# A change to a kernel

A Trainium2 kernel in raw Bass. Each change is traced through the code before it is run; then its result is given, and at the end why.

## The inputs

From the reference program:

~~~python
kernel_name = 'mk_gnn_resnorm_d2_gnn_r8_3ee653'
~~~

The reference program's inputs, by name, type and shape:

~~~text
x: float32 [6250, 64]
src: int32 [200000]
dst: int32 [200000]
edge_type_32: int32 [200000]
edge_weight: float32 [200000]
L0_gnn_weight: float32 [4, 64, 64]
L0_gnn_w_comp: float32 [32, 4]
L0_gnn_bias: float32 [64]
L1_gnn_W: float32 [64, 64]
L1_gnn_b: float32 [64]
~~~

## The kernel

This version passes the check below. Parts that the changes do not touch are left out, as marked.

~~~python
import concourse.bass as bass
from concourse import mybir
from contextlib import ExitStack
N = 6250
E = 200000
D = 64
R = 32
B = 4
P = 128
CH = 8
U = 3
WIN = 44
CHUNKS = -(-E // P)
ITERS = CHUNKS // (CH * U)
TAIL = CHUNKS - ITERS * CH * U
GROUPS = ITERS * U + 1
BLOCKS = -(-CHUNKS // P)
LEFT = CHUNKS - (BLOCKS - 1) * P
TURN = 4
TURNS = -(-BLOCKS // TURN)
STEPS = (ITERS + 1) * U
TILES = -(-N // P)
WB = 107
DEG_WIN = 2 * P
NPAD = TILES * P + max(WIN, WB)
BATCH = 7
BATCHES = TILES // BATCH
HALF = B // 2
EXTRA = -(-N // WIN)
DENSE = U * CH
QUAD = 4
QUADS = CH // QUAD
QUARTERS = U * QUADS
DENSE_CHUNKS = ITERS * DENSE
SPREAD = 7
LANE = P // QUAD
LEAST = 91
BLK = TILES * WB
# ... lines 39 to 44 left out
TURNED_AT = (11, 20, 29, 39, 48, 57)
# ... lines 46 to 53 left out
OPEN = (8, 18, 27, 36, 46, 55)
# ... lines 55 to 58 left out
BANKS = 4
# ... lines 60 to 73 left out
        last = max([e for e in QUOTA if TURNED_AT[e] + 2 <= i], default=0)
# ... lines 75 to 82 left out
    rest = []
# ... lines 84 to 88 left out
UNITS = [unit for step in range(ITERS * U) for unit in VISITS[step]] + LEFT_OVER + REST
BEGUN = [sum(len(VISITS[m]) for m in range(n)) for n in range(ITERS * U + 1)]
# ... lines 91 to 115 left out
LAST = N - (TILES - 1) * P
def gnn_two_layers(nc, x, src, dst, etype, eweight, w0, w_comp, bias0, w1, bias1, out):
    f32 = mybir.dt.float32
    i32 = mybir.dt.int32
# ... lines 120 to 123 left out
    AX = mybir.AxisListType
    table = nc.dram_tensor("x1_table", (TILES * P, D), f32, kind="Internal").ap()
# ... lines 126 to 128 left out
    SRC, DST, TYPE, WEIGHT = range(4)
    COLUMN = {SRC: 0, DST: 1, WEIGHT: 2}
    ctx = ExitStack()
    with ctx:
# ... lines 133 to 136 left out
        def sem(name):
            return ctx.enter_context(nc.semaphore(name))
        ident = sb("ident", [P, P])
        ones = sb("ones", [P, P + 1])
# ... lines 141 to 149 left out
        worst = sb("worst", [P, 2])
        last_offsets = sb("last_offsets", [1, ITERS])
        edges = sb("edges", [P, 3, CHUNKS])
        sources, dests, weights = (edges[:, COLUMN[a], :] for a in (SRC, DST, WEIGHT))
# ... lines 154 to 170 left out
        deg_iota = ones[:, 1:P + 1].bitcast(f16)
# ... lines 172 to 193 left out
        dst_by_group = setup_words(2 * P * CH).bitcast(i32).rearrange("p (h e) -> p h e", h=2)
        key_iota_f = setup_words(2 * KEYS).rearrange("p (v t) -> p v t", t=2)
        key_pairs = setup_words(KEYS).bitcast(f16).rearrange("p (v t) -> p v t", t=2)
        diag = setup_words(4 * P).rearrange("p (d e) -> p d e", d=4)
# ... lines 198 to 204 left out
        first_lanes = setup_words(2 * CH * LANE).rearrange("p (h c l) -> p h c l", h=2, l=LANE)
        first_nodes = setup_words(2 * CH * SPREAD).rearrange("p (h c w) -> p h c w", h=2, w=SPREAD)
# ... lines 207 to 216 left out
        base = first_room[0:1, key_words_at[3] + CHUNKS:key_words_at[3] + CHUNKS + GROUPS]
# ... lines 218 to 220 left out
        not_early = sb("not_early", [1, 1])
        early_flag = sb("early_flag", [1, 1], i32)
        bounds = sb("bounds", [1, 5])
        zero = sb("zero", [P, 1])
# ... lines 225 to 232 left out
        x_nodes = sb("x_nodes", [P, TILES, D])
        room = sb("room", [P, 2 * BLK])
        edge_rows = room[:, 0:3 * BLOCKS * P].rearrange("p (a t e) -> p a t e", a=3, t=BLOCKS)
        blocks_out = room[:, :].rearrange("p (b h w) -> p b h w", b=2, h=TILES)
        h_nodes = room[:, 0:TILES * D].rearrange("p (t f) -> p t f", f=D)
        partials = sb("partials", [P, 2, WB])
        acc_room = sb("acc_room", [P, HALF * NPAD])
        acc0 = acc_room[:, 0:HALF * NPAD].rearrange("p (b n) -> p b n", b=HALF)
# ... lines 241 to 266 left out
        std = sb("std", [P, BATCH])
# ... lines 268 to 272 left out
        turn_ps = [types_ps, coefs_ps]
# ... lines 274 to 285 left out
        node_ps = pb("node_ps", [P, 512])
# ... lines 287 to 289 left out
        window_ps, parts_ps = sums_ps[0], sums_ps[1]
        y_ps = [window_ps, parts_ps]
        deg_keys_ps = sums_ps[2]
        x_loaded = sem("x_loaded")
        params_loaded = sem("params_loaded")
        dst_loaded = sem("dst_loaded")
        consts_ready = sem("consts_ready")
        pool_step = sem("pool_step")
        params_zeroed = sem("params_zeroed")
        diag_ready = sem("diag_ready")
        bases_spread = sem("bases_spread")
        passes_ready = sem("passes_ready")
        start_step = sem("start_step")
        bases_read = sem("bases_read")
        base_ready = sem("base_ready")
        base_again = sem("base_again")
        rows_loaded = {a: sem(f"rows_loaded{a}") for a in (SRC, DST, WEIGHT)}
        rows_are_float = {a: sem(f"rows_are_float{a}") for a in (SRC, DST)}
        types_loaded = [sem(f"types_loaded{r}") for r in range(2)]
        type_step = sem("type_step")
# ... lines 310 to 315 stand in the diff
        idx_ready = sem("idx_ready")
        gathers_begun = sem("gathers_begun")
        counts_reset = sem("counts_reset")
# ... lines 319 to 342 left out
        early_step = sem("early_step")
        early_ready = sem("early_ready")
# ... lines 345 to 351 left out
        firsts_ready = sem("firsts_ready")
        row_counted = sem("row_counted")
        rows_known = sem("rows_known")
        keys_spread = sem("keys_spread")
        window_keys_ready = sem("window_keys_ready")
        chunks_local = sem("chunks_local")
# ... lines 358 to 390 left out
        deg_iota_ready = sem("deg_iota_ready")
        degs_summed = sem("degs_summed")
        degs_taken = sem("degs_taken")
        y_stored = sem("y_stored")
# ... lines 395 to 409 left out
        START_ITERS = [(i0, min(i0 + 512 // DENSE, ITERS)) for i0 in range(0, ITERS, 512 // DENSE)]
        START_BANKS = [dense_ps[0][:, :], node_ps[:, :], parts_ps[:, :], window_ps[:, 400:512]]
        def slot_is_free(step):
            return step + FREE - (U - 1)
        def load_passes(engine):
            engine.wait_ge(passes_ready, 1)
            return engine.value_load(n_passes[0:1, 0:1], min_val=1, max_val=EXTRA + 1)
        def load_early(engine):
            engine.wait_ge(early_ready, 1)
            return engine.value_load(early_flag[0:1, 0:1], min_val=0, max_val=1)
        def turned_before(h):
# ... lines 421 to 439 stand in the diff
                load_rows(sp, a)
            sp.wait_ge(params_zeroed, 2)
            for j in range(4):
                sp.dma_start(wc_blocks[R * j:R * j + R, j, 0:B], w_comp[:, :]).then_inc(params_loaded, 16)
            for h in range(2):
                sp.dma_start(w0_sb[D * h:D * h + D, :, :], w0[HALF * h:HALF * h + HALF].rearrange("b i o -> i b o")).then_inc(params_loaded, 16)
            sp.dma_start(w1_deg[0:D, 0:D], w1[:, :]).then_inc(params_loaded, 16)
            for h in range(2):
                sp.dma_start(w1_twice[D * h:D * h + D, :], w1[:, :]).then_inc(params_loaded, 16)
# ... lines 449 to 455 stand in the diff
            passes = load_passes(sp)
            early = load_early(sp)
            whole_types = etype[0:ITERS * U * CH * P].rearrange("(i q c e) -> i q c e", q=QUARTERS, c=4, e=P)
            last_types = etype[ITERS * U * CH * P:CHUNKS * P].rearrange("(c e) -> c e", e=P)
# ... lines 460 to 469 left out
            def store_block(b, h):
                done = tiles_done(h)
                sp.wait_ge(chunk_copied, b * DENSE + DENSE + FREE_BANKS)
                sp.dma_start(block_table[bass.ds(b * P, P), done * WB:BLK],
                             blocks_out[:, h % 2, done:TILES, :].rearrange("p h w -> p (h w)")).then_inc(blocks_stored[h % 2], 16)
# ... lines 475 to 492 left out
            with sp.If(early == 1):
# ... lines 494 to 510 left out
                at = BEGUN[-1] + n_early_slots
# ... lines 512 to 516 left out
            with sp.If(early == 0):
                with sp.Fori(0, passes) as k:
                    for i in range(2):
                        load_types(k, i, i)
                    with sp.Fori(0, ITERS // 2 - 1) as m:
                        for r in range(2):
                            load_types(k, m * 2 + (r + 2), r)
                    load_types(k, ITERS - 1, 0)
                    load_last_types(k, 1)
                sp.sem_inc(room_free, 1)
# ... lines 527 to 534 stand in the diff
            nc.gpsimd.memset(ident[:, :], 0.0).then_inc(pool_step, 1)
            pool.wait_ge(pool_step, 2)
            nc.gpsimd.affine_select(out=ident[:, :], in_=ident[:, :], compare_op=ALU.not_equal, fill=1.0, base=0,
                                    pattern=[[-1, P]], channel_multiplier=1).then_inc(consts_ready, 1)
            nc.gpsimd.iota(node_of_deg[:, :], pattern=[[0, 1]], base=0, channel_multiplier=1,
                           allow_small_or_imprecise_dtypes=True).then_inc(row_counted, 1)
            nc.gpsimd.iota(window_row[:, :, :], pattern=[[0, B], [1, WIN]], base=1, channel_multiplier=0,
                           allow_small_or_imprecise_dtypes=True).then_inc(row_counted, 1)
            nc.gpsimd.iota(places[:, 0, 0, :, :], pattern=[[SPREAD, B], [0, WIN]], base=0, channel_multiplier=0,
                           allow_small_or_imprecise_dtypes=True).then_inc(row_counted, 1)
            nc.gpsimd.iota(type_steps, pattern=[[0, 4], [1, R]], base=0, channel_multiplier=0,
                           allow_small_or_imprecise_dtypes=True).then_inc(consts_ready, 1)
            nc.gpsimd.iota(win_iota_sb[:, :], pattern=[[1, WIN]], base=0, channel_multiplier=0,
                           allow_small_or_imprecise_dtypes=True).then_inc(consts_ready, 1)
            nc.gpsimd.iota(win_steps, pattern=[[WIN, EXTRA]], base=WIN, channel_multiplier=0,
                           allow_small_or_imprecise_dtypes=True).then_inc(consts_ready, 1)
# ... lines 551 to 561 stand in the diff
                for j in range(chunks):
# ... lines 563 to 568 stand in the diff
                pool.sem_inc(gathers_begun, 1)
                pool.inc_swdge_sem(rows_gathered, PER_PASS, mode="sub")
# ... lines 571 to 583 stand in the diff
            with pool.Fori(0, passes) as k:
                gather_all(0, k)
            early = load_early(pool)
            def preset(b):
                ts = tiles_of(b)
                pool.wait_ge(x1_normed, b + 1)
                nc.gpsimd.tensor_tensor(h_nodes[:, ts, :], x_nodes[:, ts, :], bias1_bc[:, :].unsqueeze(1).to_broadcast([P, BATCH, D]),
# ... lines 591 to 610 left out
        def _(act):
            load_rows(act, SRC)
            edge = P * CH
            act.dma_start(next_first[:, 0, :], dst[edge:edge + P * edge].rearrange("(g e) -> g e", e=edge)[:, 0:4]).then_inc(nexts_loaded, 16)
            last = GROUPS - 2 - P
            act.dma_start(next_first[0:last, 1, :],
                          dst[(P + 1) * edge:(P + 1 + last) * edge].rearrange("(g e) -> g e", e=edge)[:, 0:4]).then_inc(nexts_loaded, 16)
            act.dma_start(next_first[last:last + 1, 1, 0:1],
# ... lines 619 to 640 stand in the diff
                act.wait_ge(rows_read, step + 1 + FREE)
                act.wait_ge(group_summed, step - 1 + FREE)
                nc.scalar.copy(parts[:, q, :, :], parts_ps[:, 0:QUADS * D].rearrange("p (k f) -> p k f", f=D)).then_inc(part_copied, count)
            def take_root(layer, b):
                act.wait_ge(var_ready, layer * BATCHES + b + 1)
                nc.scalar.activation(std[:, :], var_eps[:, :], ACT.Sqrt).then_inc(std_ready, 1)
# ... lines 647 to 650 left out
            def store_x1(b):
                act.wait_ge(x1_normed, b + 1)
                act.dma_start(table[b * BATCH * P:(b + 1) * BATCH * P, :].rearrange("(t p) f -> p t f", p=P),
                              x_nodes[:, tiles_of(b), :]).then_inc(x1_stored, 16)
            def clear_upper(b):
                act.wait_ge(nodes_out, b + 1)
                cols = slice(b * BATCH * P, (b + 1) * BATCH * P)
                nc.scalar.copy(acc1[D:P, cols], zero[D:P, 0:1].to_broadcast([P - D, BATCH * P])).then_inc(upper_cleared, 1)
            def copy_self(b, part, bank):
                t0, t1 = ((0, 4), (4, BATCH))[part]
# ... lines 661 to 692 left out
            with act.If(early == 1):
                def index(i, s):
                    index_group(rows_read, i * U + s, i * U + s, s, CH, 1)
# ... lines 696 to 709 left out
                for i in range(FIRST_REGULAR, ITERS):
                    turned = TURNED_AT.index(i - 1) if i - 1 in TURNED_AT else None
# ... lines 712 to 750 left out
            with act.If(early == 0):
# ... lines 752 to 765 left out
                with act.Fori(0, passes) as k:
                    step0 = (k + passes) * STEPS
# ... lines 768 to 777 left out
        def _(pe):
            pe.sem_inc(group_summed, FREE)
            pe.sem_inc(rows_read, FREE)
# ... lines 781 to 838 stand in the diff
            early = load_early(pe)
            def look_up_coefs(step, s, chunks, count):
                pe.wait_ge(types_hot, step + 1 + FREE_TYPES)
# ... lines 842 to 913 left out
            def transform(layer, b, bank):
                for t in range(BATCH):
                    cols = slice((b * BATCH + t) * P, (b * BATCH + t + 1) * P)
                    if layer == 0:
                        to = bank[:, t * D:(t + 1) * D]
# ... lines 919 to 923 left out
            def turn_x1(b, part, bank):
                t0, t1 = ((0, 4), (4, BATCH))[part]
# ... lines 926 to 972 left out
            with pe.If(early == 1):
# ... lines 974 to 992 left out
                for i in range(FIRST_REGULAR, ITERS):
                    turns = TURNED_AT.index(i) if i in TURNED_AT else None
                    turned = TURNED_AT.index(i - 1) if i - 1 in TURNED_AT else None
# ... lines 996 to 1054 left out
                bank = dense_ps[len(UNITS) % BANKS]
# ... lines 1056 to 1063 left out
            with pe.If(early == 0):
# ... lines 1065 to 1073 left out
                pe.wait_ge(window_added, passes * STEPS + FREE)
# ... lines 1075 to 1083 left out
                with pe.Fori(0, passes) as k:
# ... lines 1085 to 1087 left out
                    with pe.Fori(0, ITERS) as i:
# ... lines 1089 to 1091 left out
                pe.wait_ge(window_added, passes * 2 * STEPS + FREE)
                for b in range(BATCHES):
                    if b:
                        pe.wait_ge(nodes_read, BATCHES + b)
# ... lines 1096 to 1102 stand in the diff
            dve.wait_ge(params_zeroed, 1)
            for j in range(4):
                nc.vector.memset(wc_blocks[R * j:R * j + R, j, B:B + 1], 1.0)
            nc.vector.memset(deg_columns[:, :], 1.0)
            nc.vector.memset(deg_of_groups[:, :], 0.0)
            nc.vector.memset(zero[:, :], 0.0)
            nc.vector.memset(w1_deg[0:D, D:D + 1], 0.0)
            nc.vector.memset(w1_deg[D:D + 1, 0:D], 0.0)
            nc.vector.memset(w1_deg[D:D + 1, D:D + 1], 1.0).then_inc(params_zeroed, 1)
# ... lines 1112 to 1140 left out
            known_step(nc.vector.scalar_tensor_tensor(node_of_row[:, :], basis_of_row[:, :], -float(LANE), node_of_deg[:, :], ALU.mult, ALU.add))
            whole_parts(basis_of_row[:, :], node_of_row[:, :], SPREAD)
            known_step(nc.vector.scalar_tensor_tensor(node_of_row[:, :], basis_of_row[:, :], -float(SPREAD), node_of_row[:, :], ALU.mult, ALU.add))
            known_step(nc.vector.tensor_scalar(basis_of_row[:, :], basis_of_row[:, :], float(SPREAD), None, ALU.mult))
            row_of = places[:, 0, 0, :, :]
            known_step(nc.vector.tensor_scalar(row_of, row_of, basis_of_row[:, 0:1], None, ALU.is_equal))
            known_step(nc.vector.tensor_tensor(window_row[:, :, :], window_row[:, :, :], row_of, ALU.mult))
            known_step(nc.vector.tensor_scalar(window_row[:, :, :], window_row[:, :, :], -1.0, None, ALU.add))
# ... lines 1149 to 1155 stand in the diff
                nc.vector.tensor_reduce(lo_of[0:n, h, :], of_chunks, AX.X, ALU.min)
                nc.vector.tensor_reduce(hi_of[0:n, h, :], of_chunks, AX.X, ALU.max)
                nc.vector.tensor_copy(first_of[0:n, h, :], of_chunks[:, :, 0]).then_inc(start_step, 1)
            dve.wait_ge(start_step, 3)
            for h in range(2):
                n = P if h == 0 else GROUPS - P
                nc.vector.tensor_reduce(lo[0:n, h:h + 1], lo_of[0:n, h, :], AX.X, ALU.min)
                nc.vector.tensor_reduce(hi[0:n, h:h + 1], hi_of[0:n, h, :], AX.X, ALU.max).then_inc(start_step, 1)
            dve.wait_ge(start_step, 5)
            nc.vector.tensor_tensor(span[:, :], hi[:, :], lo[:, :], ALU.subtract).then_inc(start_step, 1)
            dve.wait_ge(start_step, 6)
            dve.wait_ge(consts_ready, 6)
            for h in range(2):
                nc.vector.tensor_scalar(diag[:, h, :], ident[:, :], lo[:, h:h + 1], None, ALU.mult).then_inc(diag_ready, 1)
                nc.vector.tensor_scalar(diag[:, 2 + h, :], ident[:, :], span[:, h:h + 1], None, ALU.mult).then_inc(diag_ready, 1)
            nc.vector.tensor_copy(first_lanes, first_of[:, :, :].unsqueeze(3).to_broadcast([P, 2, CH, LANE])).then_inc(firsts_ready, 1)
            nc.vector.tensor_copy(first_nodes, first_of[:, :, :].unsqueeze(3).to_broadcast([P, 2, CH, SPREAD])).then_inc(firsts_ready, 1)
# ... lines 1173 to 1210 left out
            whole = GROUPS - 1
# ... lines 1212 to 1219 left out
            nc.vector.tensor_scalar(deg_keys[0:rows, whole:GROUPS], deg_keys_ps[0:rows, whole:GROUPS], node_of_deg[0:rows, 0:1], None,
                                    ALU.add).then_inc(window_keys_ready, 1)
            for b, at in enumerate(TURNED_AT):
                last = nc.vector.tensor_reduce(least_behind[:, b:b + 1], first_base[0:1, (at - 1) * U + 1:GROUPS], AX.X, ALU.min)
            last.then_inc(early_step, 1)
            dve.wait_ge(early_step, 1)
            for b in range(BATCHES - 1):
                nc.vector.tensor_scalar(reached[:, b:b + 1], least_behind[:, b:b + 1], float((b + 1) * BATCH * P), None, ALU.is_lt)
                at = (OPEN[b] - 1) * U
                last = nc.vector.tensor_scalar(reached[:, BATCHES - 1 + b:BATCHES + b], first_base[0:1, at:at + 1],
                                               float((b + 1) * BATCH * P - WB), None, ALU.is_gt)
            last.then_inc(early_step, 1)
            dve.wait_ge(early_step, 2)
            nc.vector.tensor_reduce(not_early[:, :], reached[:, :], AX.X, ALU.add).then_inc(early_step, 1)
            dve.wait_ge(early_step, 3)
# ... lines 1235 to 1270 stand in the diff
            nc.vector.tensor_tensor(wc_rest, wc_blocks[:, :, :], wc_part[0][:, :, :], ALU.subtract).then_inc(wc_step, 1)
            dve.wait_ge(wc_step, 1)
            nc.vector.tensor_copy(wc_part[1][:, :, :], wc_rest).then_inc(wc_ready, 1)
# ... lines 1274 to 1280 stand in the diff
            early = load_early(dve)
            def take_locals():
                nc.vector.tensor_tensor(tail_local[:, :], dests[:, DENSE_CHUNKS:CHUNKS], first_base[:, GROUPS - 1:GROUPS].to_broadcast([P, TAIL]),
                                        ALU.subtract).then_inc(windows_known, 1)
                nc.vector.tensor_copy(base_int[:, :], first_base[0:1, :]).then_inc(windows_known, 1)
                for n, (bank, (i0, i1)) in enumerate(zip(START_BANKS, START_ITERS)):
                    cols = slice(i0 * DENSE, i1 * DENSE)
                    dve.wait_ge(starts_spread, n + 1)
                    nc.vector.tensor_tensor(dests[:, cols], dests[:, cols], bank[:, 0:(i1 - i0) * DENSE], ALU.subtract).then_inc(chunks_local, 1)
                dve.wait_ge(windows_known, 2)
                dve.wait_ge(starts_spread, len(START_ITERS) + 1)
                nc.vector.tensor_tensor(dests[:, DENSE_CHUNKS:CHUNKS], dests[:, DENSE_CHUNKS:CHUNKS], window_ps[:, 508:508 + TAIL],
                                        ALU.subtract).then_inc(chunks_local, 1)
                dve.wait_ge(chunks_local, len(START_ITERS) + 1)
            def take_starts():
                dve.wait_ge(starts_copied, 1)
                nc.vector.tensor_tensor(start_room, starts[0:1, :, :], starts[0:1, :, 0:1].to_broadcast([1, ITERS, DENSE]),
                                        ALU.subtract).then_inc(starts_ready, 1)
                dve.wait_ge(starts_ready, 1)
                nc.vector.tensor_scalar(offsets[:, :, :], start_room, 0.0, float(WB - SPREAD), ALU.max, ALU.min).then_inc(offsets_ready, 1)
            def make_keys(piece):
# ... lines 1302 to 1306 left out
                hi, rest, to_next = key_room[0][:, 0:n, :], key_room[1][:, 0:n, :], key_room[2][:, 0:n, 0:DENSE - 1]
                done = piece * KEY_STEPS
                at = [0]
                def step(instruction):
                    at[0] += 1
                    instruction.then_inc(key_step, 1)
                    dve.wait_ge(key_step, done + at[0])
# ... lines 1314 to 1432 left out
            def first_windows(done):
                whole = (GROUPS - 1) * CH
# ... lines 1435 to 1470 left out
            def end_norm(layer, b):
# ... lines 1472 to 1475 left out
                dve.wait_ge(var_ready, layer * BATCHES + b + 1)
                dve.wait_ge(std_ready, layer * BATCHES + b + 1)
# ... lines 1478 to 1480 left out
                step(nc.vector.scalar_tensor_tensor(rstd[:, :], newton, 1.5, rstd[:, :], ALU.add, ALU.mult), 10)
                if b < BATCHES - 1:
                    step(nc.vector.scalar_tensor_tensor(neg_mean_rstd[:, :], mean[:, :], -1.0, rstd[:, :], ALU.mult, ALU.mult), 11)
                    dve.sem_inc(norm_ready, 1)
                else:
                    step(nc.vector.tensor_tensor(nodes[:, ts, :], nodes[:, ts, :], mean[:, :].unsqueeze(2).to_broadcast([P, BATCH, D]),
                                                 ALU.subtract), 11)
                    nc.vector.tensor_tensor(nodes[:, ts, :], nodes[:, ts, :], rstd[:, :].unsqueeze(2).to_broadcast([P, BATCH, D]),
# ... lines 1489 to 1495 stand in the diff
                ts = tiles_of(b)
                above = acc0[:, 1, b * BATCH * P:b * BATCH * P + BATCH * D].rearrange("p (t f) -> p t f", f=D)
                dve.wait_ge(nodes_out, b + 1)
                nc.vector.tensor_tensor(above, bank[:, 0:BATCH * D].rearrange("p (t f) -> p t f", t=BATCH),
# ... lines 1500 to 1502 left out
                nc.vector.tensor_tensor(x_nodes[:, ts, :], x_nodes[:, ts, :], above, ALU.add).then_inc(x1_step, 1)
                dve.wait_ge(x1_step, 2 * b + 2)
                take_stats(0, b)
            def invert_degs(to, degs, scratch, done):
                nc.vector.tensor_scalar(scratch, degs, 0.0, None, ALU.is_gt)
                nc.vector.tensor_scalar(to, degs, TINY, None, ALU.max).then_inc(deg_step, 1)
                dve.wait_ge(deg_step, done + 1)
                nc.vector.reciprocal(to, to).then_inc(deg_step, 1)
                dve.wait_ge(deg_step, done + 2)
                nc.vector.tensor_tensor(to, to, scratch, ALU.mult).then_inc(deg_step, 1)
                dve.wait_ge(deg_step, done + 3)
            def take_y(b, rows):
                ts = tiles_of(b)
                dve.wait_ge(nodes_out, BATCHES + b + 1)
                nc.vector.tensor_tensor(y_room, rows, inv_deg[:, tiles_of(b)].unsqueeze(2).to_broadcast([P, BATCH, D]), ALU.mult).then_inc(nodes_read, 1)
# ... lines 1518 to 1522 left out
            with dve.If(early == 1):
# ... lines 1524 to 1548 left out
                def find_tiles():
# ... lines 1550 to 1556 left out
                    rows, whole = CH * SPREAD, ITERS * U
# ... lines 1558 to 1753 left out
~~~

## The check

Each version is built for the chip and then run in the instruction-level simulator with its race detector on. The run must end, and the outputs must be finite and agree with the reference within bounds. A version can fail by a data race, a semaphore race, a deadlock, NaN or inf, wrong values, a read of memory that it has not written, or a refusal by the build. The simulator fills memory that was never written with NaN and refuses most reads of bytes that still belong to an earlier tile.

## Change 1, to the kernel above

~~~diff
--- before.py
+++ after.py
@@ -310,6 +310,8 @@
         wc_step = sem("wc_step")
         wc_ready = sem("wc_ready")
         sources_ready = sem("sources_ready")
+        first_rows_loaded = sem("first_rows_loaded")
+        weights_ready = sem("weights_ready")
         acc_zeroed = sem("acc_zeroed")
         rows_turned = sem("rows_turned")
         edges_ready = sem("edges_ready")
@@ -421,19 +423,26 @@
             return sum(at < h for at in TURNED_AT)
         def tiles_of(b):
             return slice(b * BATCH, (b + 1) * BATCH)
+        def even(n):
+            return [(0, n - n % 16), (n - n % 16, n)]
         def load_rows(queue, a):
             to = edge_rows[:, COLUMN[a], :, :] if a == WEIGHT else edge_rows[:, COLUMN[a], :, :].bitcast(i32)
             rows = edge_arrays[a].rearrange("(c e) -> c e", e=P)
             whole = (BLOCKS - 1) * P
-            queue.dma_start(to[:, 0:BLOCKS - 1, :], rows[0:whole, :].rearrange("(t p) e -> p t e", p=P)).then_inc(rows_loaded[a], 16)
+            cuts = (0, TURN, BLOCKS - 1) if a == SRC else (0, BLOCKS - 1)
+            for t0, t1 in zip(cuts, cuts[1:]):
+                loaded = first_rows_loaded if (a, t0) == (SRC, 0) else rows_loaded[a]
+                queue.dma_start(to[:, t0:t1, :], rows[t0 * P:t1 * P, :].rearrange("(t p) e -> p t e", p=P)).then_inc(loaded, 16)
             queue.wait_ge(room_zeroed, 1)
-            queue.dma_start(to[0:LEFT, BLOCKS - 1, :], rows[whole:CHUNKS, :]).then_inc(rows_loaded[a], 16)
+            for p0, p1 in even(LEFT):
+                queue.dma_start(to[p0:p1, BLOCKS - 1, :], rows[whole + p0:whole + p1, :]).then_inc(rows_loaded[a], 16)
         @block.sync
         def _(sp):
             sp.dma_start(dst_by_group[:, 0, :], dst[0:P * P * CH].rearrange("(g e) -> g e", g=P)).then_inc(dst_loaded, 16)
             rest = GROUPS - 1 - P
-            sp.dma_start(dst_by_group[0:rest, 1, :],
-                         dst[P * P * CH:(GROUPS - 1) * P * CH].rearrange("(g e) -> g e", g=rest)).then_inc(dst_loaded, 16)
+            of_rest = dst[P * P * CH:(GROUPS - 1) * P * CH].rearrange("(g e) -> g e", g=rest)
+            for p0, p1 in even(rest):
+                sp.dma_start(dst_by_group[p0:p1, 1, :], of_rest[p0:p1, :]).then_inc(dst_loaded, 16)
             sp.dma_start(dst_by_group[rest:rest + 1, 1, :],
                          dst[(CHUNKS - CH) * P:CHUNKS * P].rearrange("(g e) -> g e", g=1)).then_inc(dst_loaded, 16)
             for a in (DST, WEIGHT):
@@ -449,7 +458,8 @@
             sp.dma_start(bias0_bc[:, :], bias0.rearrange("(a o) -> a o", a=1).to_broadcast([P, D])).then_inc(params_loaded, 16)
             sp.dma_start(bias1_bc[:, :], bias1.rearrange("(a o) -> a o", a=1).to_broadcast([P, D])).then_inc(params_loaded, 16)
             sp.dma_start(x_nodes[:, 0:TILES - 1, :], x[0:(TILES - 1) * P, :].rearrange("(t p) f -> p t f", p=P)).then_inc(x_loaded, 16)
-            sp.dma_start(x_nodes[0:LAST, TILES - 1, :], x[(TILES - 1) * P:N, :]).then_inc(x_loaded, 16)
+            for p0, p1 in even(LAST):
+                sp.dma_start(x_nodes[p0:p1, TILES - 1, :], x[(TILES - 1) * P + p0:(TILES - 1) * P + p1, :]).then_inc(x_loaded, 16)
             for r in range(2):
                 sp.sem_inc(blocks_stored[r], 16)
                 sp.sem_inc(partials_stored[r], 16 * FIRST_PARTIAL[r])
@@ -527,8 +537,9 @@
             sp.wait_ge(y_normed, BATCHES)
             sp.dma_start(out[(BATCHES - 1) * BATCH * P:(TILES - 1) * P, :].rearrange("(t p) f -> p t f", p=P),
                          h_nodes[:, (BATCHES - 1) * BATCH:TILES - 1, :]).then_inc(y_stored, 16)
-            sp.dma_start(out[(TILES - 1) * P:N, :], h_nodes[0:LAST, TILES - 1, :]).then_inc(y_stored, 16)
-            sp.wait_ge(y_stored, 16 * (BATCHES + 1))
+            for p0, p1 in even(LAST):
+                sp.dma_start(out[(TILES - 1) * P + p0:(TILES - 1) * P + p1, :], h_nodes[p0:p1, TILES - 1, :]).then_inc(y_stored, 16)
+            sp.wait_ge(y_stored, 16 * (BATCHES + 2))
         @block.gpsimd
         def _(pool):
             nc.gpsimd.memset(ones[:, 0:P], 1.0).then_inc(pool_step, 1)
@@ -551,11 +562,6 @@
             nc.gpsimd.memset(gathered_rows[:, :, :, D:D + 1], 1.0).then_inc(consts_ready, 1)
             nc.gpsimd.iota(key_iota_f, pattern=[[1, KEYS], [0, 2]], base=0, channel_multiplier=0,
                            allow_small_or_imprecise_dtypes=True).then_inc(consts_ready, 1)
-            nc.gpsimd.memset(acc0[:, :, :], 0.0).then_inc(acc_zeroed, 1)
-            pool.wait_ge(bases_spread, 1)
-            nc.gpsimd.iota(deg_iota, pattern=[[1, DEG_WIN]], base=0, channel_multiplier=0,
-                           allow_small_or_imprecise_dtypes=True).then_inc(deg_iota_ready, 1)
-            passes = load_passes(pool)
             def gather_group(step, s, chunks, rows):
                 pool.wait_ge(idx_ready, step + 1)
                 pool.sem_inc(gathers_begun, 1)
@@ -563,6 +569,12 @@
                     pool.indirect_dma_start(gathered_rows[:, s, j, 0:D], None, rows,
                                             bass.IndirectOffsetOnAxis(ap=idx[:, s, j:j + 1], axis=0)
                                             ).then_inc(rows_gathered[s], 16)
+            for s in range(U):
+                gather_group(s, s, CH, x[:, :])
+            pool.wait_ge(bases_spread, 1)
+            nc.gpsimd.iota(deg_iota, pattern=[[1, DEG_WIN]], base=0, channel_multiplier=0,
+                           allow_small_or_imprecise_dtypes=True).then_inc(deg_iota_ready, 1)
+            passes = load_passes(pool)
             pool.sem_inc(counts_reset, 1)
             def reset_counts(kk):
                 pool.wait_ge(group_summed, kk * STEPS + FREE)
@@ -571,13 +583,17 @@
                 pool.drain().then_inc(counts_reset, 1)
             def gather_all(layer, k):
                 step0 = (k + passes if layer else k) * STEPS
+                rows = table[:, :] if layer else x[:, :]
                 if layer:
                     reset_counts(k + passes)
+                    for s in range(U):
+                        gather_group(step0 + s, s, CH, rows)
                 else:
                     with pool.If(k > 0):
                         reset_counts(k)
-                rows = table[:, :] if layer else x[:, :]
-                with pool.Fori(0, ITERS) as i:
+                        for s in range(U):
+                            gather_group(step0 + s, s, CH, rows)
+                with pool.Fori(1, ITERS) as i:
                     for s in range(U):
                         gather_group(step0 + i * U + s, s, CH, rows)
                 gather_group(step0 + ITERS * U, 0, TAIL, rows)
@@ -619,22 +635,40 @@
                           dst[(GROUPS - 1) * edge:(GROUPS - 1) * edge + 1].rearrange("(g e) -> g e", e=1)).then_inc(nexts_loaded, 16)
             act.dma_start(next_first[last + 1:last + 2, 1, 0:1],
                           dst[CHUNKS * P - 1:CHUNKS * P].rearrange("(g e) -> g e", e=1)).then_inc(nexts_loaded, 16)
-            act.wait_ge(params_zeroed, 2)
-            nc.scalar.activation(std[:, 0:1], zero[:, :], ACT.Sqrt)
-            act.wait_ge(rows_loaded[SRC], 32)
             rows = edge_rows[:, SRC, :, :]
-            nc.scalar.copy(rows[:, 0:BLOCKS - 1, :], rows[:, 0:BLOCKS - 1, :].bitcast(i32)).then_inc(rows_are_float[SRC], 1)
-            nc.scalar.copy(rows[0:LEFT, BLOCKS - 1, :], rows[0:LEFT, BLOCKS - 1, :].bitcast(i32)).then_inc(rows_are_float[SRC], 1)
-            for m, t in enumerate(range(0, BLOCKS, TURN)):
+            def take_sources(m):
+                t = m * TURN
                 n = min(TURN * P, CHUNKS - t * P)
                 act.wait_ge(rows_turned, m + 1)
                 nc.scalar.copy(sources[:, t * P:t * P + n], turn_ps[m % 2][:, 0:n]).then_inc(sources_ready, 1)
-            act.wait_ge(sources_ready, TURNS)
             def index_group(done, step, g, s, chunks, count):
                 act.wait_ge(done, slot_is_free(step))
                 nc.scalar.copy(idx[:, s, 0:chunks], sources[:, bass.ds(g * CH, chunks)]).then_inc(idx_ready, count)
+            act.wait_ge(first_rows_loaded, 16)
+            nc.scalar.copy(rows[:, 0:TURN, :], rows[:, 0:TURN, :].bitcast(i32)).then_inc(rows_are_float[SRC], 1)
+            take_sources(0)
+            act.wait_ge(sources_ready, 1)
             for s in range(U):
                 index_group(rows_read, s, s, s, CH, 1)
+            act.wait_ge(rows_loaded[SRC], 48)
+            nc.scalar.copy(rows[:, TURN:BLOCKS - 1, :], rows[:, TURN:BLOCKS - 1, :].bitcast(i32)).then_inc(rows_are_float[SRC], 1)
+            nc.scalar.copy(rows[0:LEFT, BLOCKS - 1, :], rows[0:LEFT, BLOCKS - 1, :].bitcast(i32)).then_inc(rows_are_float[SRC], 1)
+            act.wait_ge(rows_loaded[DST], 48)
+            rows = edge_rows[:, COLUMN[DST], :, :]
+            nc.scalar.copy(rows[:, 0:BLOCKS - 1, :], rows[:, 0:BLOCKS - 1, :].bitcast(i32)).then_inc(rows_are_float[DST], 1)
+            nc.scalar.copy(rows[0:LEFT, BLOCKS - 1, :], rows[0:LEFT, BLOCKS - 1, :].bitcast(i32)).then_inc(rows_are_float[DST], 1)
+            for m in range(1, TURNS):
+                take_sources(m)
+            act.wait_ge(sources_ready, TURNS)
+            act.wait_ge(params_zeroed, 2)
+            nc.scalar.activation(std[:, 0:1], zero[:, :], ACT.Sqrt)
+            for h in range(HALF):
+                last = nc.scalar.copy(acc0[:, h, :], zero[:, 0:1].to_broadcast([P, NPAD]))
+            last.then_inc(acc_zeroed, 1)
+            for m, t in enumerate(range(0, BLOCKS, TURN)):
+                n = min(TURN * P, CHUNKS - t * P)
+                act.wait_ge(rows_turned, 2 * TURNS + m + 1)
+                nc.scalar.copy(weights[:, t * P:t * P + n], turn_ps[m % 2][:, 0:n]).then_inc(weights_ready, 1)
             passes = load_passes(act)
             early = load_early(act)
             def copy_part(step, q, count):
@@ -781,58 +815,60 @@
             pe.sem_inc(dense_summed, FREE_HOTS)
             pe.sem_inc(block_applied, FIRST_APPLIED)
             pe.wait_ge(consts_ready, 6)
-            turned = 0
-            for a in (SRC, DST, WEIGHT):
-                if a == WEIGHT:
-                    pe.wait_ge(rows_loaded[a], 32)
-                else:
-                    pe.wait_ge(rows_are_float[a], 2)
-                for t0 in range(0, BLOCKS, TURN):
-                    if a == SRC and turned >= 2:
-                        pe.wait_ge(sources_ready, turned - 1)
-                    elif turned > TURNS + 1:
-                        pe.wait_ge(edges_ready, turned - TURNS - 1)
-                    for t in range(t0, min(t0 + TURN, BLOCKS)):
-                        n = min(P, CHUNKS - t * P)
-                        last = nc.tensor.transpose(turn_ps[turned % 2][:, (t - t0) * P:(t - t0) * P + n],
-                                                   edge_rows[0:n, COLUMN[a], t, :], ident[0:n, 0:n])
+            def turn_rows(a, banks):
+                for m in banks:
+                    n = (SRC, DST, WEIGHT).index(a) * TURNS + m
+                    if n >= 2 * TURNS + 2:
+                        pe.wait_ge(weights_ready, n - 2 * TURNS - 1)
+                    elif n >= TURNS + 2:
+                        pe.wait_ge(edges_ready, n - TURNS - 1)
+                    elif n >= 2:
+                        pe.wait_ge(sources_ready, n - 1)
+                    for t in range(m * TURN, min(m * TURN + TURN, BLOCKS)):
+                        rows = min(P, CHUNKS - t * P)
+                        at = t % TURN * P
+                        last = nc.tensor.transpose(turn_ps[n % 2][:, at:at + rows], edge_rows[0:rows, COLUMN[a], t, :], ident[0:rows, 0:rows])
                     last.then_inc(rows_turned, 1)
-                    turned += 1
-                if a == SRC:
-                    pe.wait_ge(diag_ready, 4)
-                    for h in range(2):
-                        n = P if h == 0 else GROUPS - P
-                        nc.tensor.matmul(node_ps[:, P * h:P * h + n], ones[:, 0:P], diag[:, h, 0:n], start=True, stop=True)
-                        last = nc.tensor.matmul(node_ps[:, 256 + P * h:256 + P * h + n], ones[:, 0:P], diag[:, 2 + h, 0:n],
-                                                start=True, stop=True)
-                    pe.wait_ge(firsts_ready, 3)
-                    for h in range(2):
-                        last = nc.tensor.matmul(node_ps[:, 452:453], ones[:, 0:P], worst[:, h:h + 1], start=(h == 0), stop=(h == 1))
-                    last.then_inc(bases_spread, 1)
-                    for h in range(2):
-                        n = P if h == 0 else GROUPS - 1 - P
-                        at = P * h
-                        for k in range(QUADS):
-                            firsts = first_lanes[0:n, h, QUAD * k:QUAD * k + QUAD, :].rearrange("p c l -> p (c l)")
-                            nc.tensor.matmul(window_ps[:, k * GROUPS + at:k * GROUPS + at + n], firsts, ident[0:n, 0:n], start=True, stop=True)
-                        firsts = first_nodes[0:n, h, :, :].rearrange("p c w -> p (c w)")
-                        nc.tensor.matmul(deg_keys_ps[0:CH * SPREAD, at:at + n], firsts, ident[0:n, 0:n], start=True, stop=True)
-                    n, at = GROUPS - P, GROUPS - 1
-                    nc.tensor.matmul(window_ps[0:TAIL * LANE, at:at + 1], first_lanes[0:n, 1, CH - TAIL:CH, :].rearrange("p c l -> p (c l)"),
-                                     ident[0:n, n - 1:n], start=True, stop=True)
-                    nc.tensor.matmul(deg_keys_ps[0:TAIL * SPREAD, at:at + 1], first_nodes[0:n, 1, CH - TAIL:CH, :].rearrange("p c w -> p (c w)"),
-                                     ident[0:n, n - 1:n], start=True, stop=True).then_inc(keys_spread, 1)
-                    pe.wait_ge(sources_ready, TURNS)
-                if a == DST:
-                    pe.wait_ge(edges_ready, TURNS)
-                    pe.wait_ge(bases_read, 1)
-                    pe.wait_ge(window_keys_ready, 1)
-                    for bank, (i0, i1) in zip(START_BANKS, START_ITERS):
-                        nc.tensor.matmul(bank[:, 0:(i1 - i0) * DENSE], ident[:, 0:1].to_broadcast([P, P]),
-                                         dests[:, i0 * DENSE:i1 * DENSE], start=True, stop=True).then_inc(starts_spread, 1)
-                    nc.tensor.matmul(window_ps[:, 508:508 + TAIL], ident[:, 0:1].to_broadcast([P, P]),
-                                     dests[:, DENSE_CHUNKS:CHUNKS], start=True, stop=True).then_inc(starts_spread, 1)
-            pe.wait_ge(edges_ready, 2 * TURNS)
+            pe.wait_ge(rows_are_float[SRC], 1)
+            turn_rows(SRC, range(1))
+            pe.wait_ge(diag_ready, 4)
+            for h in range(2):
+                n = P if h == 0 else GROUPS - P
+                nc.tensor.matmul(node_ps[:, P * h:P * h + n], ones[:, 0:P], diag[:, h, 0:n], start=True, stop=True)
+                last = nc.tensor.matmul(node_ps[:, 256 + P * h:256 + P * h + n], ones[:, 0:P], diag[:, 2 + h, 0:n],
+                                        start=True, stop=True)
+            pe.wait_ge(firsts_ready, 3)
+            for h in range(2):
+                last = nc.tensor.matmul(node_ps[:, 452:453], ones[:, 0:P], worst[:, h:h + 1], start=(h == 0), stop=(h == 1))
+            last.then_inc(bases_spread, 1)
+            for h in range(2):
+                n = P if h == 0 else GROUPS - 1 - P
+                at = P * h
+                for k in range(QUADS):
+                    firsts = first_lanes[0:n, h, QUAD * k:QUAD * k + QUAD, :].rearrange("p c l -> p (c l)")
+                    nc.tensor.matmul(window_ps[:, k * GROUPS + at:k * GROUPS + at + n], firsts, ident[0:n, 0:n], start=True, stop=True)
+                firsts = first_nodes[0:n, h, :, :].rearrange("p c w -> p (c w)")
+                nc.tensor.matmul(deg_keys_ps[0:CH * SPREAD, at:at + n], firsts, ident[0:n, 0:n], start=True, stop=True)
+            n, at = GROUPS - P, GROUPS - 1
+            nc.tensor.matmul(window_ps[0:TAIL * LANE, at:at + 1], first_lanes[0:n, 1, CH - TAIL:CH, :].rearrange("p c l -> p (c l)"),
+                             ident[0:n, n - 1:n], start=True, stop=True)
+            nc.tensor.matmul(deg_keys_ps[0:TAIL * SPREAD, at:at + 1], first_nodes[0:n, 1, CH - TAIL:CH, :].rearrange("p c w -> p (c w)"),
+                             ident[0:n, n - 1:n], start=True, stop=True).then_inc(keys_spread, 1)
+            pe.wait_ge(rows_are_float[SRC], 3)
+            turn_rows(SRC, range(1, TURNS))
+            pe.wait_ge(rows_are_float[DST], 2)
+            turn_rows(DST, range(TURNS))
+            pe.wait_ge(rows_loaded[WEIGHT], 48)
+            turn_rows(WEIGHT, range(TURNS))
+            pe.wait_ge(edges_ready, TURNS)
+            pe.wait_ge(bases_read, 1)
+            pe.wait_ge(window_keys_ready, 1)
+            for bank, (i0, i1) in zip(START_BANKS, START_ITERS):
+                nc.tensor.matmul(bank[:, 0:(i1 - i0) * DENSE], ident[:, 0:1].to_broadcast([P, P]),
+                                 dests[:, i0 * DENSE:i1 * DENSE], start=True, stop=True).then_inc(starts_spread, 1)
+            nc.tensor.matmul(window_ps[:, 508:508 + TAIL], ident[:, 0:1].to_broadcast([P, P]),
+                             dests[:, DENSE_CHUNKS:CHUNKS], start=True, stop=True).then_inc(starts_spread, 1)
+            pe.wait_ge(weights_ready, TURNS)
             pe.wait_ge(wc_ready, 3)
             pe.wait_ge(params_loaded, 16 * N_PARAMS)
             passes = load_passes(pe)
@@ -1096,7 +1132,6 @@
                     transform(1, b, sums_ps[0])
         @block.vector
         def _(dve):
-            nc.vector.memset(room[:, 3 * BLOCKS * P:2 * BLK], 0.0)
             nc.vector.memset(edge_rows[:, :, BLOCKS - 1, :], 0.0).then_inc(room_zeroed, 1)
             nc.vector.memset(x_nodes[:, TILES - 1, :], 0.0)
             nc.vector.memset(wc_blocks[:, :, :], 0.0).then_inc(params_zeroed, 1)
@@ -1149,7 +1184,8 @@
             known_step(nc.vector.tensor_copy(span[:, 0:1], node_of_deg[:, :]))
             whole_parts(span[:, 1:2], node_of_deg[:, :], SPREAD)
             known_step(nc.vector.scalar_tensor_tensor(node_of_deg[:, :], span[:, 1:2], -float(SPREAD), span[:, 0:1], ALU.mult, ALU.add))
-            dve.wait_ge(dst_loaded, 48)
+            nc.vector.memset(room[:, 3 * BLOCKS * P:2 * BLK], 0.0)
+            dve.wait_ge(dst_loaded, 64)
             for h in range(2):
                 n = P if h == 0 else GROUPS - P
                 of_chunks = dst_by_group[0:n, h, :].rearrange("p (c e) -> p c e", e=P)
@@ -1235,36 +1271,27 @@
             nc.vector.tensor_tensor(not_early[:, :], not_early[:, :], n_further[0:1, :], ALU.add).then_inc(early_step, 1)
             dve.wait_ge(early_step, 4)
             nc.vector.tensor_tensor(not_early[:, :], not_early[:, :], bounds[:, 4:5], ALU.add).then_inc(early_step, 1)
-            for a in (DST,):
-                dve.wait_ge(rows_loaded[a], 32)
-                rows = edge_rows[:, COLUMN[a], :, :]
-                nc.vector.tensor_copy(rows[:, 0:BLOCKS - 1, :], rows[:, 0:BLOCKS - 1, :].bitcast(i32)).then_inc(rows_are_float[a], 1)
-                nc.vector.tensor_copy(rows[0:LEFT, BLOCKS - 1, :], rows[0:LEFT, BLOCKS - 1, :].bitcast(i32)).then_inc(rows_are_float[a], 1)
-            turned = TURNS
-            for a in (DST, WEIGHT):
-                for t in range(0, BLOCKS, TURN):
-                    n = min(TURN * P, CHUNKS - t * P)
-                    dve.wait_ge(rows_turned, turned + 1)
-                    nc.vector.tensor_copy(edges[:, COLUMN[a], t * P:t * P + n], turn_ps[turned % 2][:, 0:n]).then_inc(edges_ready, 1)
-                    turned += 1
-                if a == DST:
-                    dve.wait_ge(edges_ready, TURNS)
-                    of_iters = dests[0:1, 0:DENSE_CHUNKS].rearrange("p (i c) -> p i c", c=DENSE)
-                    nc.vector.tensor_tensor(last_offsets[:, :], of_iters[:, :, DENSE - 1], of_iters[:, :, 0], ALU.subtract).then_inc(early_step, 1)
-                    dve.wait_ge(early_step, 6)
-                    nc.vector.tensor_reduce(bounds[:, 0:1], last_offsets[:, :], AX.X, ALU.max)
-                    nc.vector.tensor_reduce(bounds[:, 1:2], last_offsets[:, :], AX.X, ALU.min).then_inc(early_step, 1)
-                    dve.wait_ge(early_step, 7)
-                    nc.vector.tensor_scalar(bounds[:, 2:3], bounds[:, 0:1], float(WB - SPREAD), None, ALU.is_gt)
-                    nc.vector.tensor_scalar(bounds[:, 3:4], bounds[:, 1:2], float(LEAST - SPREAD), None, ALU.is_lt).then_inc(early_step, 1)
-                    dve.wait_ge(early_step, 8)
-                    nc.vector.tensor_tensor(bounds[:, 2:3], bounds[:, 2:3], bounds[:, 3:4], ALU.add).then_inc(early_step, 1)
-                    dve.wait_ge(early_step, 9)
-                    nc.vector.tensor_tensor(not_early[:, :], not_early[:, :], bounds[:, 2:3], ALU.add).then_inc(early_step, 1)
-                    dve.wait_ge(early_step, 10)
-                    nc.vector.tensor_scalar(not_early[:, :], not_early[:, :], 0.0, None, ALU.is_gt).then_inc(early_step, 1)
-                    dve.wait_ge(early_step, 11)
-                    nc.vector.tensor_scalar(early_flag[:, :], not_early[:, :], -1.0, 1.0, ALU.mult, ALU.add).then_inc(early_ready, 1)
+            for m, t in enumerate(range(0, BLOCKS, TURN)):
+                n = min(TURN * P, CHUNKS - t * P)
+                dve.wait_ge(rows_turned, TURNS + m + 1)
+                nc.vector.tensor_copy(dests[:, t * P:t * P + n], turn_ps[(TURNS + m) % 2][:, 0:n]).then_inc(edges_ready, 1)
+            dve.wait_ge(edges_ready, TURNS)
+            of_iters = dests[0:1, 0:DENSE_CHUNKS].rearrange("p (i c) -> p i c", c=DENSE)
+            nc.vector.tensor_tensor(last_offsets[:, :], of_iters[:, :, DENSE - 1], of_iters[:, :, 0], ALU.subtract).then_inc(early_step, 1)
+            dve.wait_ge(early_step, 6)
+            nc.vector.tensor_reduce(bounds[:, 0:1], last_offsets[:, :], AX.X, ALU.max)
+            nc.vector.tensor_reduce(bounds[:, 1:2], last_offsets[:, :], AX.X, ALU.min).then_inc(early_step, 1)
+            dve.wait_ge(early_step, 7)
+            nc.vector.tensor_scalar(bounds[:, 2:3], bounds[:, 0:1], float(WB - SPREAD), None, ALU.is_gt)
+            nc.vector.tensor_scalar(bounds[:, 3:4], bounds[:, 1:2], float(LEAST - SPREAD), None, ALU.is_lt).then_inc(early_step, 1)
+            dve.wait_ge(early_step, 8)
+            nc.vector.tensor_tensor(bounds[:, 2:3], bounds[:, 2:3], bounds[:, 3:4], ALU.add).then_inc(early_step, 1)
+            dve.wait_ge(early_step, 9)
+            nc.vector.tensor_tensor(not_early[:, :], not_early[:, :], bounds[:, 2:3], ALU.add).then_inc(early_step, 1)
+            dve.wait_ge(early_step, 10)
+            nc.vector.tensor_scalar(not_early[:, :], not_early[:, :], 0.0, None, ALU.is_gt).then_inc(early_step, 1)
+            dve.wait_ge(early_step, 11)
+            nc.vector.tensor_scalar(early_flag[:, :], not_early[:, :], -1.0, 1.0, ALU.mult, ALU.add).then_inc(early_ready, 1)
             dve.wait_ge(params_loaded, 16 * N_PARAMS)
             nc.vector.tensor_copy(wc_part[0][:, :, :], wc_blocks[:, :, :]).then_inc(wc_ready, 1)
             dve.wait_ge(wc_ready, 1)
@@ -1274,7 +1301,7 @@
             dve.wait_ge(wc_ready, 2)
             nc.vector.tensor_tensor(wc_part[2][:, :, :], wc_rest, wc_part[1][:, :, :], ALU.subtract).then_inc(wc_ready, 1)
             nc.vector.tensor_scalar(neg_bias0[:, :], bias0_bc[:, :], -1.0, None, ALU.mult).then_inc(bias_ready, 1)
-            dve.wait_ge(edges_ready, 2 * TURNS)
+            dve.wait_ge(weights_ready, TURNS)
             dve.wait_ge(bias_ready, 1)
             dve.wait_ge(acc_zeroed, 1)
             passes = load_passes(dve)
@@ -1489,7 +1516,7 @@
                                             ALU.mult).then_inc(normed[layer], 1)
             def add_bias(b):
                 ts = tiles_of(b)
-                dve.wait_ge(x_loaded, 32)
+                dve.wait_ge(x_loaded, 48)
                 nc.vector.tensor_tensor(x_nodes[:, ts, :], x_nodes[:, ts, :], bias0_bc[:, :].unsqueeze(1).to_broadcast([P, BATCH, D]),
                                         ALU.add).then_inc(x1_step, 1)
             def take_x1(b, bank):
~~~

### Trace

1. The hunks in order.
 - Semaphores: `first_rows_loaded` and `weights_ready` are new.
 - `even(n)` splits row DMAs: `load_rows` (with SRC blocks 0-3 apart), the rest of `dst_by_group`, the last tile of `x`, and the last tile of `out`. Counts on `rows_loaded`, `dst_loaded`, `x_loaded`, `y_stored` move.
 - Pool: the `acc0` memset leaves, three gathers move ahead of `deg_iota`, and `gather_all` peels iteration 0.
 - Act: converts SRC in three copies, indexes early, converts DST, zeroes `acc0`, copies weights.
 - PE: `turn_rows` replaces the loop. The banks are `turn_ps`; the waits are on `sources_ready`, `edges_ready`, `weights_ready`.
 - DVE: the memset of the `room` tail moves down, the DST conversion and weight copies leave, and waits change.

2. Constants: CHUNKS = 1563, ITERS = 65, TAIL = 3, GROUPS = 196, BLOCKS = 13, LEFT = 27, TURNS = 4, STEPS = 198, TILES = 49, LAST = 106, NPAD = 6379.

3. Splits. `even(27)` gives (0,16),(16,27); `even(67)` gives (0,64),(64,67); `even(106)` gives (0,96),(96,106). No piece is empty and the pieces cover every row. The SRC cuts (0,4,12) put 16 on `first_rows_loaded` and 16 on `rows_loaded[SRC]`; the two left pieces add 32, so 48. DST and WEIGHT have one DMA plus two, so 48. Waits read 48 in all three cases. `dst_loaded`: 1 + 2 + 1 DMAs = 64, and the wait is 64. `x_loaded`: 48 against 48. `y_stored`: the old count was eight DMAs; one more makes nine = BATCHES + 2.

4. Could a partial DMA count satisfy a wait? The Trainium skill's DMA page warns that a shared semaphore below its full total does not tell which transfer landed. Each wait above asks for the total of all DMAs on that semaphore, and SRC's early piece has a semaphore of its own, waited for at 16. This closes.

5. Left block against zeroing: `memset(edge_rows[:, :, BLOCKS - 1, :], 0.0).then_inc(room_zeroed, 1)` precedes both left pieces through `queue.wait_ge(room_zeroed, 1)`. Blocks 0 to 11 do not meet that memset.

6. Start of the chain. Act waits `first_rows_loaded` 16 and converts blocks 0-3 (`rows_are_float[SRC]` = 1). PE waits `consts_ready` 6: Pool's increments are `ident`, `type_steps`, `win_iota_sb`, `win_steps`, the ones column and `key_iota_f`, all before the moved gathers. PE turns n = 0; act copies it, waits `sources_ready` 1, and indexes groups 0-2, chunks 0-23, inside the first 512 columns. `slot_is_free(2)` is FREE, supplied by `pe.sem_inc(rows_read, FREE)` before PE's first wait.

7. Do Pool's early gathers close a cycle? Pool waits `idx_ready` 1, 2, 3, needing act, PE bank 0, one DMA, Pool's own earlier `consts_ready` increments and, through act's wait on `room_zeroed`, DVE's first memset. It then waits `bases_spread`, needing DVE's `diag_ready` and `firsts_ready`, whose visible inputs are Pool iotas already issued and DMAs. No cycle is visible.

8. Are the early gathers' destinations in use? Columns 0:D of `gathered_rows` receive data; the memset writes column D only. The allocation lines are left out, so aliasing of setup buffers cannot be fully checked. The old unordered memset of column D for every slot makes an overlay by multi-column setup tiles implausible.

9. Gather counts. Layer 0, k = 0: steps 0-2 come from the prelude, `Fori(1, ITERS)` gives 3 to 194, and the tail gives 195. For k > 0 the `If` resets first, then issues the three. Layer 1 resets, then issues three from `table`. Each pass still issues each step once, in order. For pass 0 the increments precede `counts_reset`, but no reset subtracts anything there. Later resets still wait for `group_summed` before the subtraction.

10. Banks. n = 0, 1: no wait. n = 2, 3: `sources_ready` 1, 2. n = 4, 5: `sources_ready` 3, 4. n = 6, 7: `edges_ready` 1, 2. n = 8, 9: `edges_ready` 3, 4. n = 10, 11: `weights_ready` 1, 2. Each is the copy of turn n - 2, the last user of the bank. Readers: act SRC `m % 2`, DVE `(TURNS + m) % 2`, act weights `m % 2` with wait 8 + m + 1; TURNS is even, so parities agree. In the last turn m = 3, t = 12, rows = 27, at = 0, and the reader takes n = 1563 - 1536 = 27 columns.

11. Does act/PE/DVE deadlock? Act converts the rest of SRC (count 3) and DST (2) before `take_sources(1)`. PE turns n = 1 after count 3, n = 2 after the copy of 0, n = 3 after the copy of 1, so act gets its four. DST turns need DVE to reach its copies; DVE's earlier visible waits are on `dst_loaded`, `consts_ready` and its own increments, and PE's `keys_spread` work is issued before the DST turns. Act then needs `params_zeroed` 2, early in DVE, zeroes, and waits `rows_turned` 9 to 12, which need `edges_ready` 3 and 4 and its own first two copies. DVE waits on `weights_ready` only after all four copies. Nothing loops.

12. `acc0`: `zero` is written before DVE's second `params_zeroed` increment, and act waits 2. Both halves precede `acc_zeroed` on a queue the Trainium skill calls strict FIFO, and the increment rides the second copy. The broadcast has 6379 elements, below ScalarE's 64K limit. DVE's `wait_ge(acc_zeroed, 1)` still precedes the passes. The two copies write disjoint halves.

13. The `room` tail memset, words 4992 to 10486, moves past the known steps. Does it wipe or race anything? At its old place nothing ordered it against SP's first DMA into `dst_by_group` or Pool's iotas, so those do not lie there. DVE's own earlier scratch has hidden allocations. Later users of `blocks_out` come after `passes_ready`, and DVE's printed `start_step` increments follow the memset. No conflict is visible.

14. Is `room` reused while weights are still being turned? Act passes `rows_turned` 12 before `load_passes`; DVE waits `weights_ready` 4. PE waits `weights_ready` 4 before `types_ps` and `coefs_ps` take their later use. The start matmuls read `dests` after `edges_ready` 4 and reuse `window_ps` after `window_keys_ready`, as needed.

15. `edges_ready` now ends at 4. A hidden wait for 8 would hang, as a hidden wait of 32 on `x_loaded` would be too weak. The printed waits for both are all adapted; omitted lines cannot decide it.

16. Weighing: counts, bank parities and the dependency chains close. The riskiest new access is the early gather, whose index read is closed by `pool.wait_ge(idx_ready, step + 1)` together with act's `wait_ge(sources_ready, 1)`. What remains is hidden aliasing or a stale hidden wait. The forecast is a pass.

Verdict before the run: it passes the check (chance of passing: 83 in 100).

### Result

The version failed with a data race.

~~~text
PsumBankConflict: PSUM bank conflict (core 0): DVE READ(sums_ps0) and the earlier PE WRITE(sums_ps0) both use PSUM bank 3, partitions 0-31, and nothing orders them: the earlier instruction is PE instruction #58 and engine DVE is only synchronized with PE instructions through #57.
Prior Instruction I-30798 :  PE Matmult out=[dt.float32@sums_ps0_set+508:[[512, 128], [1, 3]]] in=[dt.float32@edges_set+3123:[[4689, 128], [1, 3]], dt.float32@ident_set:[[128, 128], [0, 128]]] start_tensor_calc=True stop_tensor_calc=True tile_size=(128, 128) tile_position=(0, 0)  update:S[starts_spread]++1
Current Instruction I-54325 : DVE TensorTensor wait:S[starts_spread]>=4 out=[dt.float32@edges_set+3075:[[4689, 128], [1, 48]]] in=[dt.float32@edges_set+3075:[[4689, 128], [1, 48]], dt.float32@sums_ps0_set+400:[[512, 128], [1, 48]]] op=AluOpType.subtract  update:S[chunks_local]++1
~~~

## Trying a fix

PE #58 is the fifth start matmul: it writes `window_ps[:, 508:508 + TAIL]`, words 508 to 510 of sums_ps0. The fourth subtraction of the loop in DVE's `take_locals` reads words 400 to 447 of that bank after only `starts_spread` 4, which covers #57. Columns are disjoint, but the bank and quadrant are shared. In the passing kernel PE issued all five matmuls before turning WEIGHT, and DVE's weight copies waited on those turns, so DVE was past the fifth. The change moves `turn_rows(WEIGHT, range(TURNS))` ahead of the matmuls and hands the copies to act, so `dve.wait_ge(weights_ready, TURNS)` proves nothing about them. DVE must wait for all five before its readers. A wait beside that wait restores the old order for every later reader, where one inside `take_locals` would cover only its own reads.

~~~diff
--- before.py
+++ after.py
@@ -1303,4 +1303,5 @@
             nc.vector.tensor_scalar(neg_bias0[:, :], bias0_bc[:, :], -1.0, None, ALU.mult).then_inc(bias_ready, 1)
             dve.wait_ge(weights_ready, TURNS)
+            dve.wait_ge(starts_spread, len(START_ITERS) + 1)
             dve.wait_ge(bias_ready, 1)
             dve.wait_ge(acc_zeroed, 1)
~~~

START_ITERS has four ranges, so the count is five, and all five increments come before PE's next wait. They need `edges_ready` 4, `bases_read` and `window_keys_ready`; the first is issued before the new wait, and the others likely are, so no cycle appears. The fourth subtraction is then ordered after #58. Remaining risk is a fault in left-out lines that the race hid, such as a stale wait on `edges_ready` 8 or `x_loaded`. Chance of passing: 80 in 100.

The patched version passed the check.

The run confirms that the new wait orders the fourth subtraction after the fifth matmul; a chip was not tried. The fault is cured with more order than needed: the first three subtractions now also wait for all five matmuls, giving up that overlap. "would cover only its own reads" is false: a wait in `take_locals` also holds DVE's later instructions. "before its readers" is too wide: only `window_ps[:, 400:512]` shares the fifth matmul's bank.

## Why change 1 failed

The rule is in the Trainium skill's PSUM page: a TensorE write and a VectorE read in one bank and quadrant at the same time collide, disjoint columns included, and colliding reads mostly return wrong data. Before the change DVE's own `rows_turned` waits for WEIGHT protected these lines. A chip would be harmed whenever the two overlap; how often is not run.

The trace in hindsight. Step 14 stopped short. It checked only when the start matmuls may begin, "reuse `window_ps` after `window_keys_ready`, as needed", and never set their DVE readers against a later matmul in the same bank. No step names `take_locals`. Working out `START_ITERS` gives four entries, so the last reader's bank is `window_ps[:, 400:512]`, beside the tail at 508, and on that trip `dve.wait_ge(starts_spread, n + 1)` stops one short.

Step 11 listed DVE's move to `weights_ready` but tested it only for deadlock. It did not ask which orders the removed `rows_turned` waits for WEIGHT had carried.

Step 16 is false where it says that the dependency chains close and that what remains is hidden aliasing or a stale hidden wait. The wait that fell short is printed in `take_locals`.

Step 12 leans on strict FIFO for the first `acc0` copy. The increment rides the second copy on that same queue, so waiting for it covers the first copy as well; the patched version keeps that form. Step 8 argues about aliasing from the earlier kernel's lack of ordering, which is weak support rather than a proof.

To carry over. When a change reorders PE work or moves a wait from one engine to another, list what the old wait also ordered. For each PSUM access, check that every access by another engine to the same bank and quadrant is ordered before it or after it, not just the matmul that wrote the columns read.
